# A change to a kernel

A Trainium2 kernel in raw Bass. Each change is traced through the code before it is run; then its result is given, and at the end why.

## The inputs

From the reference program:

~~~python
kernel_name = 'mk_prb_d1_jaxref_r4_4b6281'
~~~

The reference program's inputs, by name, type and shape:

~~~text
L0_attn_hidden_states: float32 [1, 2048, 512]
L0_attn_in_proj_w: float32 [2048, 512]
L0_attn_conv_w: float32 [1024, 4]
L0_attn_conv_b: float32 [1024]
L0_attn_x_proj_w: float32 [64, 1024]
L0_attn_dt_proj_w: float32 [1024, 32]
L0_attn_dt_proj_b: float32 [1024]
L0_attn_A: float32 [1024, 16]
L0_attn_D: float32 [1024]
L0_attn_out_proj_w: float32 [512, 1024]
L0_ffn_gate_w: float32 [64, 512]
L0_ffn_w_gate: float32 [64, 512, 352]
L0_ffn_w_up: float32 [64, 512, 352]
L0_ffn_w_down: float32 [64, 352, 512]
L0_ffn_sw_gate: float32 [512, 704]
L0_ffn_sw_up: float32 [512, 704]
L0_ffn_sw_down: float32 [704, 512]
~~~

## The kernel

This version passes the check below. Parts that the changes do not touch are left out, as marked.

~~~python
from contextlib import ExitStack
import concourse.bass as bass
from concourse import mybir
F32 = mybir.dt.float32
I32 = mybir.dt.int32
U32 = mybir.dt.uint32
F32R = mybir.dt.float32r
ALU = mybir.AluOpType
ACT = mybir.ActivationFunctionType
AX = mybir.AxisListType.X
P = 128
T, H = 2048, 512
KH = H // P
CH = 512
NCH = T // CH
TJ = CH // P
DI, NS, RANK, TAPS = 1024, 16, 32, 4
ND = DI // P
STEPS = NCH * ND
E, TOPK, CAP, I = 64, 6, 64, 352
NP = E // 2
ISH = 704
NI = (ISH + P - 1) // P
ITAIL = ISH - (NI - 1) * P
IK = [(0, 128), (128, 128), (256, 96)]
XS = H + E
ROWS = T + CAP
GS = 2
NG = NS // GS
EPS = 1e-5
HD = P // 2
JD = 4
BTC = JD * NS
# ... lines 34 to 36 left out
NBUF = 4
assert NP == STEPS
def stage1(nc, io, keep):
    with ExitStack() as ctx:
        def sb(name, shape, dt=F32):
            return ctx.enter_context(nc.sbuf_tensor(name, shape, dt))
        def ps(name, shape):
            return ctx.enter_context(nc.psum_tensor(name, shape, F32))
        def sem(name):
            return ctx.enter_context(nc.semaphore(name))
        ssm, ident, gidx, sidx = keep["ssm"], keep["ident"], keep["gidx"], keep["sidx"]
# ... lines 48 to 54 stand in the diff
        cw = sb("conv_w", [P, ND, TAPS])
        cb = sb("conv_b", [P, ND])
        stats = sb("ln_stats", [P, TJ, 6])
        mv = sb("ln_mean_var", [P, TJ, 2])
        vare = sb("ln_var_eps", [P, TJ])
# ... lines 60 to 66 stand in the diff
        sm = sb("exp_sum", [P, TJ])
        rs = sb("exp_rsum", [P, TJ])
        m8 = sb("top8", [P, TJ, 8])
        ix = sb("top8_index", [P, TJ, 8], U32)
        ixf = sb("top8_index_f", [P, TJ, 8])
        eioi = sb("expert_iota_i", [P, TJ, E], I32)
        eio = sb("expert_iota", [P, TJ, E])
        tioi = sb("token_rank_i", [P, NCH * TJ], I32)
# ... lines 75 to 81 stand in the diff
        lst = sb("slot_rank", [E, CAP])
        lt1 = sb("slot_tmp1", [E, CAP])
        lt2 = sb("slot_tmp2", [E, CAP])
        lidx = sb("slot_token", [E, CAP])
        lid2 = sb("slot_token_pairs", [NP, 2 * CAP])
        xr = sb("conv_in", [P, ND, CH + TAPS - 1])
        xt = sb("conv_out", [P, ND, CH])
# ... lines 89 to 95 stand in the diff
        pV = pS[0:E, :]
        pL_gather = pIn[0][:, 0:NP]
        pL_scatter = pIn[1][0:CAP, 0:E]
        s_x, s_w = sem("x_loaded"), sem("weights_loaded")
        s_const, s_ident = sem("constants_set"), sem("identity_set")
        s_var, s_rstd, s_xn = sem("var_ready"), sem("rstd_ready"), sem("xn_ready")
        s_xT, s_xnT = sem("xT_in_psum"), sem("xnT_ready")
        s_lps, s_lT, s_lg = sem("logitsT_in_psum"), sem("logitsT_ready"), sem("logits_in_psum")
        s_sh, s_ex, s_sc = sem("shift_ready"), sem("exp_ready"), sem("scores_ready")
        s_val, s_vps, s_V, s_list = sem("rank_ready"), sem("rankT_in_psum"), sem("rankT_ready"), sem("chunk_searched")
        s_in, s_acc, s_conv, s_xt = sem("in_proj_in_psum"), sem("conv_first_tap"), sem("conv_done"), sem("conv_out_ready")
        s_sps, s_ssm = sem("ssm_in_psum"), sem("ssm_ready")
        s_xns, s_xts, s_bcs = sem("xn_stored"), sem("xt_stored"), sem("bc_stored")
        s_whi, s_wlo, s_xhi, s_xlo = (sem(f"{n}_in_ready") for n in ("w_hi", "w_lo", "x_hi", "x_lo"))
        s_win = [sem(f"w_in_loaded{n}") for n in range(3)]
# ... lines 111 to 117 stand in the diff
        for d in range(2, ND):
# ... lines 119 to 125 stand in the diff
        @block.sync
        def _(sp):
            def load_x(c):
                if c > 0:
                    sp.wait_ge(s_x, 16 * c)
                sp.dma_start(x[:, TJ * c:TJ * c + TJ, :], io["x"][c * CH:(c + 1) * CH, :].rearrange("(j p) h -> p j h", p=P)).then_inc(s_x, 16)
            load_x(0)
            sp.dma_start(wgate[:, :, :], io["w_router"]).then_inc(s_w, 16)
            sp.dma_start(wxp[:, :, :], io["w_x_proj"]).then_inc(s_w, 16)
            sp.dma_start(cw[:, :, :], io["conv_w"]).then_inc(s_w, 16)
            sp.dma_start(cb[:, :], io["conv_b"]).then_inc(s_w, 16)
            for n in range(3):
                sp.dma_start(win[:, w_cut[n]:w_cut[n + 1], :], io["w_in"][:, w_cut[n]:w_cut[n + 1], :]).then_inc(s_win[n], 16)
            for c in range(1, NCH):
# ... lines 140 to 195 stand in the diff
            pool.memset(ident[:, :], 0.0).then_inc(s_ident, 1)
            pool.memset(mhalf[:, :], -0.5).then_inc(s_const, 1)
            pool.wait_ge(s_ident, 1)
            pool.affine_select(out=ident[:, :], in_=ident[:, :], compare_op=ALU.not_equal, fill=1.0, base=0,
                               pattern=[[-1, P]], channel_multiplier=1).then_inc(s_ident, 1)
# ... lines 201 to 213 stand in the diff
            def w_lo(c, n):
                half, d = order[n]
# ... lines 216 to 236 stand in the diff
            dve.memset(V[:, :], 0.0).then_inc(s_dve, 1)
            dve.wait_ge(s_const, 4)
# ... lines 239 to 300 stand in the diff
                chain(dve.reciprocal(rs[:, :], sm[:, :]))
# ... lines 302 to 315 stand in the diff
                                            ixf[:, :, k:k + 1].to_broadcast([P, TJ, E]), ALU.is_equal))
                settled()
                chain(dve.tensor_reduce(chosen[:, :, :].rearrange("p j e -> p (j e)"),
# ... lines 319 to 347 stand in the diff
            dve.tensor_copy(gidx[:, 0:NP], pL_gather).then_inc(s_idx, 1)
            dve.tensor_copy(gidx[:, NP:], pL_gather[:, 0:1]).then_inc(s_idx, 1)
            dve.tensor_copy(sidx[:, 1:], pL_scatter).then_inc(s_idx, 1)
            dve.tensor_copy(sidx[:, 0:1], pL_scatter[:, 0:1]).then_inc(s_idx, 1)
            dve.wait_ge(s_idx, 4)
# ... lines 353 to 489 stand in the diff
def stage2(nc, io, keep):
    with ExitStack() as ctx:
        def sb(name, shape, dt=F32):
            return ctx.enter_context(nc.sbuf_tensor(name, shape, dt))
        def ps(name, shape):
            return ctx.enter_context(nc.psum_tensor(name, shape, F32))
        def sem(name):
            return ctx.enter_context(nc.semaphore(name))
        ident, sel, gidx, sidx = keep["ident"], keep["sel"], keep["gidx"], keep["sidx"]
        diag, Cb, A, Dp, dtb = keep["diag"], keep["C"], keep["A"], keep["D"], keep["dt_b"]
        tile_in, BT, load_C, load_xT = keep["tile_in"], keep["BT"], keep["load_C"], keep["load_xT"]
        wdt, ts, xa = tile_in.wdt, tile_in.ts, tile_in.xa
        s_par, s_xa, s_wdt, s_diag, s_C = keep["s_par"], tile_in.s_xa, tile_in.s_wdt, keep["s_diag"], keep["s_C"]
        wg, wu, s_wg, s_wu = tile_in.wg, tile_in.wu, tile_in.s_wg, tile_in.s_wu
        gb, yo, si = (keep[n] for n in ("gated", "expert_y", "scatter_rows"))
        s_gst, s_sa, s_sb = keep["s_gst"], keep["s_sa"], keep["s_sb"]
        wd = sb("w_down_pair", [P, 2, len(IK), H])
        xs, sz = sb("xt_for_skip", [P, CH]), sb("silu_gate_tile", [P, CH])
# ... lines 508 to 510 left out
        dtxT = sb("dt_x_T", [P, 2, JD * P])
# ... lines 512 to 514 left out
        carry = sb("state_carry", [P, ND + STEPS, NS])
        xg = sb("tokens_of_pair", [P, 2, XS])
        xgT = sb("tokens_T", [P, KH, P])
# ... lines 518 to 537 left out
        s_xTps, s_xT, s_gps, s_ups, s_sg, s_hh, s_hTps, s_hT, s_yps, s_yo = (
# ... lines 539 to 541 left out
        s_past = sem("wait_passed2")
# ... lines 543 to 546 left out
        def _(sp):
            sp.sem_inc(s_gst, 32)
            sp.sem_inc(s_xs, 32)
            def load_wd(i):
                for m, (at, k) in enumerate(IK):
                    sp.dma_start(wd[0:k, :, m, :], io["w_down"][i][:, at:at + k, :].rearrange("a p h -> p a h")).then_inc(s_wd, 16)
# ... lines 553 to 555 left out
            for i in range(STEPS):
# ... lines 557 to 560 left out
                else:
                    sp.sem_inc(s_wdt[i % 2], 32)
# ... lines 563 to 575 left out
                else:
                    sp.sem_inc(s_xa, 16)
                sp.wait_ge(s_g, i + 1)
                sp.dma_start(xs[:, :], io["xt_d"][i]).then_inc(s_xs, 16)
                sp.dma_start(sz[:, :], io["sz_d"][i]).then_inc(s_xs, 16)
# ... lines 581 to 584 left out
                else:
                    sp.dma_start(wu[:, :, :, :].rearrange("p a k i -> p (a k i)"), io["sw_up"]).then_inc(keep["s_w3"], 16)
                sp.wait_ge(s_yps, i + 2)
                load_wd(i + 1)
            sp.wait_ge(s_g, STEPS + 1)
            sp.dma_start(io["g_d"][STEPS], gb[:, 1, :]).then_inc(s_gst, 16)
            sp.wait_ge(s_dtr, 32 * (STEPS + 1))
        @block.gpsimd
        def _(pool):
# ... lines 594 to 596 left out
            pool.iota(si[:, :, :], [[0, 2], [0, 2]], base=T, channel_multiplier=1).then_inc(s_si, 1)
            pool.wait_ge(s_yz, 1)
            for half in range(2):
                own = slice(half * CAP // 2, (half + 1) * CAP // 2)
                pool.dma_start(io["moe_a"][T:ROWS, :][own, :], yo[own, 0, :]).then_inc(s_sa, 16)
                pool.dma_start(io["moe_b"][T:ROWS, :][own, :], yo[own, 0, :]).then_inc(s_sb, 16)
            def gather(n, u):
                pool.tensor_copy(gi[:, u:u + 1], gidx[:, n:n + 1] if isinstance(n, int) else gidx[:, bass.ds(n, 1)]).then_inc(s_gi, 1)
                pool.wait_ge(s_gi, n + 1)
                pool.sem_inc(s_past, 1)
                pool.indirect_dma_start(xg[:, u, :], None, io["xn_d"],
                                        bass.IndirectOffsetOnAxis(ap=gi[:, u:u + 1].bitcast(U32), axis=0)).then_inc(s_xg[u], 16)
            def scatter(n, u, last=False):
# ... lines 610 to 612 left out
                if not last:
                    for a in range(2):
                        at = n + NP * a
# ... lines 616 to 644 left out
        def _(dve):
# ... lines 646 to 662 left out
            def gate(n, u):
# ... lines 664 to 907 left out
def stage3(nc, io, keep):
    with ExitStack() as ctx:
        def sb(name, shape, dt=F32):
            return ctx.enter_context(nc.sbuf_tensor(name, shape, dt))
        def ps(name, shape):
            return ctx.enter_context(nc.psum_tensor(name, shape, F32))
        def sem(name):
            return ctx.enter_context(nc.semaphore(name))
        xT = keep["C"]
        swg, swu = (w[:, :, :, :].rearrange("p a k i -> p (a k i)").rearrange("p (k i) -> p k i", i=ISH)
                    for w in (keep["tile_in"].wg, keep["tile_in"].wu))
# ... lines 919 to 922 left out
        wp = [sb(f"sw_parts_{n}", [P, 2, 2, KH, P], F32R) for n in ("hi", "lo")]
# ... lines 924 to 932 left out
        s_w, s_gc, s_xc = sem("weights3_loaded"), sem("gated_loaded"), sem("residuals_loaded")
        s_gu, s_sg, s_hs, s_o = sem("shared_gu_in_psum"), sem("shared_silu_ready"), sem("shared_h_ready"), sem("out_in_psum")
        s_xhi, s_xlo = sem("x_hi_ready"), sem("x_lo_ready")
        s_whi, s_wlo = sem("shared_w_hi_ready"), sem("shared_w_lo_ready")
        kp = [sb(f"out_parts_{n}", [P, 2, 2, CH], F32R) for n in ("hi", "lo")]
        s_khi, s_klo, s_kused = sem("out_hi_ready"), sem("out_lo_ready"), sem("out_parts_used")
        s_past = sem("wait_passed3")
# ... lines 940 to 945 left out
        rows = [min(P, ISH - m * P) for m in range(NI)]
        NK = ND + NI
        tiles = [(gc[:, d, :], wo[:, d, :], P) for d in range(ND)] + [(hs[0:n, m, :], swd[m][0:n, :], n) for m, n in enumerate(rows)]
# ... lines 949 to 976 left out
        def _(pool):
            pool.sem_inc(s_base, 1)
            def residuals(c):
# ... lines 980 to 982 left out
                own = slice(TJ * c, TJ * c + TJ) if isinstance(c, int) else bass.ds(TJ * c, TJ)
# ... lines 984 to 990 left out
        def _(dve):
# ... lines 992 to 995 left out
            def w_lo(tile, m):
                for a, w in enumerate((swg, swu)):
                    dve.wait_ge(s_whi, 2 * tile + (a + 1))
                    dve.tensor_tensor(wp[1][:, m % 2, a, :, 0:rows[m]], w[:, :, m * P:m * P + rows[m]],
                                      wp[0][:, m % 2, a, :, 0:rows[m]], ALU.subtract).then_inc(s_wlo, 1)
# ... lines 1001 to 1025 left out
        def _(act):
            def x_hi(c):
                own = slice(0, KH) if isinstance(c, int) else bass.ds(KH * c, KH)
# ... lines 1029 to 1034 left out
            def w_hi(m):
                for a, w in enumerate((swg, swu)):
                    act.activation(wp[0][:, m % 2, a, :, 0:rows[m]], w[:, :, m * P:m * P + rows[m]], ACT.Copy).then_inc(s_whi, 1)
            w_hi(0)
            w_hi(1)
            def silus(c):
                for m, n in enumerate(rows):
                    act.wait_ge(s_gu, NI * c + (m + 1))
                    act.wait_ge(s_hs, NI * c + (m + 1))
                    act.activation(sg[0:n, m % 2, :], pG[m % 2][0:n, :], ACT.Silu).then_inc(s_sg, 1)
# ... lines 1045 to 1047 left out
            def k_hi(c, k):
# ... lines 1049 to 1053 left out
                for a, src in enumerate(tiles[k][:2]):
                    act.activation(kp[0][0:tiles[k][2], k % 2, a, :], src, ACT.Copy).then_inc(s_khi, 1)
            act.wait_ge(s_w, 16 * (NI + 1))
            act.wait_ge(keep["s_sa"], 16 * (STEPS + 4))
            act.wait_ge(keep["s_sb"], 16 * (STEPS + 4))
# ... lines 1059 to 1068 left out
        def _(pe):
            pe.sem_inc(s_kused, 2)
            with pe.Fori(0, NCH) as c:
                pe.wait_ge(s_xlo, c + 1)
                pe.sem_inc(s_past, 1)
                for m, n in enumerate(rows):
                    pe.wait_ge(s_wlo, 2 * NI * c + (2 * m + 2))
                    pe.wait_ge(s_hs, NI * c + (m + 1))
                    pe.sem_inc(s_past, 1)
                    for pX, a in ((pG, 0), (pU, 1)):
                        parts = [(w, x, k) for w, x in ((1, xhi), (0, xlo), (0, xhi)) for k in range(KH)]
# ... lines 1080 to 1084 left out
                for k in range(NK):
                    pe.wait_ge(s_klo, 2 * NK * c + (2 * k + 2))
                    pe.sem_inc(s_past, 1)
# ... lines 1088 to 1095 left out
class TileInputs:
    def __init__(self, nc, io, ctx):
        sb = lambda name, shape: ctx.enter_context(nc.sbuf_tensor(name, shape, F32))
        self.io = io
# ... lines 1100 to 1103 left out
        self.wu = sb("w_up_pair", [P, 2, KH, I])
        self.s_wg = ctx.enter_context(nc.semaphore("w_gate_loaded"))
        self.s_wu = ctx.enter_context(nc.semaphore("w_up_loaded"))
        self.s_xa = ctx.enter_context(nc.semaphore("xt_for_dtx_loaded"))
        self.s_wdt = [ctx.enter_context(nc.semaphore(f"dt_operands_loaded{u}")) for u in range(2)]
    def load_xa(self, sp, i):
        sp.dma_start(self.xa[:, :], self.io["xt_d"][i]).then_inc(self.s_xa, 16)
    def load_gate(self, sp, i):
        sp.dma_start(self.wg[:, :, :, :], self.io["w_gate"].rearrange("n a (p k) i -> n p a k i", k=KH)[i]).then_inc(self.s_wg, 16)
    def load_up(self, sp, i):
        sp.dma_start(self.wu[:, :, :, :], self.io["w_up"].rearrange("n a (p k) i -> n p a k i", k=KH)[i]).then_inc(self.s_wu, 16)
    def load_dt(self, sp, i):
        u = i % 2
        sp.dma_start(self.wdt[:, u, :], self.io["w_dt"][i % ND]).then_inc(self.s_wdt[u], 16)
        sp.dma_start(self.ts[:, u, :], self.io["ts_d"][i // ND]).then_inc(self.s_wdt[u], 16)
def layer_kernel(nc, io):
    with ExitStack() as ctx:
        sb = lambda name, shape, dt=F32: ctx.enter_context(nc.sbuf_tensor(name, shape, dt))
        sem = lambda name: ctx.enter_context(nc.semaphore(name))
        keep = {
            "ident": sb("identity", [P, P]),
            "sel": sb("sum_over_parity", [P, HD]),
            "BT": sb("B_by_token", [P, (NCH + 1) * BTC]),
            "gidx": sb("gather_lists", [P, NP + 1], I32),
            "sidx": sb("scatter_lists", [CAP, E + 1], I32),
            "diag": sb("B_diagonals", [P, 2 * ND, CH]),
            "C": sb("C_bcast", [P, 2 * ND, CH]),
            "A": sb("A_par", [P, ND, NS]),
            "D": sb("D_par", [P, 2 * ND]),
            "dt_b": sb("dt_bias", [P, ND + 1]),
            "tile_in": TileInputs(nc, io, ctx),
            "s_sel": sem("sum_weights_set"),
            "s_par": sem("params_loaded"),
# ... lines 1137 to 1144 left out
        def load_C(sp, c, a):
            at, own = ND * (c % 2) + a, slice(c * CH, c * CH + CH)
            for p in range(2):
                row = NS + ND * p + a
                sp.dma_start(keep["C"][p * HD:p * HD + HD, at, :], io["bc_d"][row:row + 1, own].to_broadcast([HD, CH])).then_inc(keep["s_C"], 16)
        def load_xT(sp, c):
# ... lines 1151 to 1157 stand in the diff
            "expert_y": sb("expert_y", [P, 2, H]),
            "scatter_rows": sb("scatter_rows", [CAP, 2, 2], I32),
        })
        stage2(nc, io, keep)
        stage3(nc, io, keep)
def kernel(**inputs):
# ... lines 1164 to 1169 left out
    wdt = np.ascontiguousarray(v["dt_proj_w"].T.reshape(RANK, ND, P).transpose(1, 0, 2))
    col = lambda a: np.ascontiguousarray(a.reshape(ND, P).T)
# ... lines 1172 to 1174 left out
    by_parity = [xpw[:RANK]] + [xpw[RANK + at + p:RANK + at + NS:2] for at in (0, NS) for p in range(2)]
    arrays = {
        "x": v["hidden_states"].reshape(T, H),
        "w_in": tiled(wi.T).reshape(P, KH, 2 * ND, P).transpose(0, 2, 1, 3).reshape(P, 2 * ND, KH * P),
        "conv_w": tiled(v["conv_w"]),
        "conv_b": col(v["conv_b"]),
        "w_x_proj": tiled(np.concatenate(by_parity).T),
        "w_dt": wdt,
        "dt_b": np.concatenate([dtb, dtb[:, :1]], axis=1),
        "A": v["A"].reshape(ND, 2, P // 2, NS // 4, 2, 2).transpose(5, 2, 0, 3, 1, 4).reshape(P, ND, NS),
        "D": np.concatenate([col(v["D"])] * 2, axis=1),
        "w_out": tiled(v["out_proj_w"].T),
        "w_router": tiled(v["gate_w"].T),
# ... lines 1188 to 1193 left out
    io = {k: nc.dram_tensor(f"in_{k}", a.shape, F32, kind="ExternalInput").ap() for k, a in arrays.items()}
# ... lines 1195 to 1197 left out
        io[name] = nc.dram_tensor(name, shape, F32, kind="Internal").ap()
# ... lines 1199 to 1202 left out
~~~

## The check

Each version is built for the chip and then run in the instruction-level simulator with its race detector on. The run must end, and the outputs must be finite and agree with the reference within bounds. A version can fail by a data race, a semaphore race, a deadlock, NaN or inf, wrong values, a read of memory that it has not written, or a refusal by the build. The simulator fills memory that was never written with NaN and refuses most reads of bytes that still belong to an earlier tile. The race detector takes semaphore waits and drains, with what follows from them, as order. Queue order serves between TensorE's matmuls and transposes, except in the row-tile case below; on another engine it does not order a compute instruction's write after an earlier compute instruction's read, whatever the distance. It also counts as data races, when nothing orders them, two engines on one PSUM bank and 32-partition quadrant, reads included; two matmuls from different row tiles of one tiling mode into one bank and quadrant; and two Pool instructions in which different Q7 cores both read or both write the same 16 partitions, the cores being counted from each operand's start partition. A wait on an engine's compute instruction covers its earlier compute instructions. Most reads of SBUF or PSUM bytes last written under another tensor's name are refused, padding included.

## Change 1, to the kernel above

~~~diff
--- before.py
+++ after.py
@@ -48,7 +48,7 @@
         x, win, tile_in = keep["diag"], keep["C"], keep["tile_in"]
         sel, BT, diag = keep["sel"], keep["BT"], keep["diag"]
         wp = [sb(f"w_in_parts_{n}", [P, 2, KH * P], F32R) for n in ("hi", "lo")]
-        xp = [sb(f"xT_parts_{n}", [P, KH, CH], F32R) for n in ("hi", "lo")]
+        xp = [sb(f"xT_parts_{n}", [P, 2, KH, CH], F32R) for n in ("hi", "lo")]
         xnT = sb("xn_T", [P, KH, CH])
         wgate = sb("w_router", [P, KH, E])
         wxp = sb("w_x_proj", [P, ND, E])
@@ -60,7 +60,7 @@
         mhalf = sb("minus_half", [P, TJ])
         rstd = sb("ln_rstd", [P, TJ])
         xs = sb("xn_scores", [P, TJ, XS])
-        lT = sb("logits_T", [E, CH])
+        lT = sb("logits_T", [2 * E, CH // 2])
         mx = sb("logit_max", [P, TJ])
         sh = sb("logit_shift", [P, TJ, E])
         ex = sb("logit_exp", [P, TJ, E])
@@ -75,7 +75,7 @@
         tio = sb("token_rank", [P, NCH * TJ])
         sioi = sb("slot_iota_i", [E, CAP], I32)
         sio = sb("slot_iota", [E, CAP])
-        eq = sb("chosen_k", [P, TOPK, TJ * E])
+        eq = tile_in.wu[:, :, :, :].rearrange("p a k i -> p (a k i)")[:, 0:TOPK * TJ * E].rearrange("p (k n) -> p k n", k=TOPK)
         chosen = sb("chosen", [P, TJ, E])
         val = sb("rank_if_chosen", [P, TJ, E])
         V = sb("rank_candidates", [E, CAP + CH])
@@ -89,7 +89,7 @@
         zero = sb("zeros", [P, XS])
         sz = sb("silu_gate", [P, 2, CH])
         pT = ps("p_xT", [P, KH, CH])
-        pL = ps("p_logits_ssm", [E, CH])
+        pL = ps("p_logits_ssm", [2 * E, CH])
         pIn = [ps(f"p_in{b}", [P, CH]) for b in range(2)]
         pS = ps("p_small", [P, CH])
         lg = pS[:, 0:TJ * E].rearrange("p (j e) -> p j e", j=TJ)
@@ -111,7 +111,6 @@
         s_zps, s_sz, s_szs = sem("gate_in_psum"), sem("silu_gate_ready"), [sem(f"silu_gate_stored{b}") for b in range(2)]
         s_z, s_zd = sem("zeros_set"), sem("zeros_stored")
         s_dve, s_halo = sem("vector_chain"), sem("halo_moved")
-        s_past = sem("wait_passed")
         s_lid, s_lps2, s_idx = sem("lists_ready"), sem("lists_in_psum"), sem("lists_stored")
         s_xTs, s_btps, s_bt = sem("xnT_stored"), sem("BT_in_psum"), sem("BT_ready")
         order = [("x", 0), ("x", 1)]
@@ -119,7 +118,7 @@
             order += [("x", d)] + ([("gate", d - 2)] if d - 2 < ND // 2 else [])
         order += [("gate", d) for d in range(ND // 2, ND)]
         w_cut = (0, ND // 2, ND + ND // 2, 2 * ND)
-        LATE = 2
+        LATE, RSTD_AT, RANKS_AT, RANKS_TURN, X_TURN, PER_CHUNK = 2, 10, 6, 9, 12, (T // P) // (NCH - 1)
         bank = {tile: n % 2 for n, tile in enumerate(order)}
         xn_v = io["xn_d"][0:T, :].rearrange("(c j p) h -> c p j h", p=P, j=TJ)
         block = ctx.enter_context(nc.Block())
@@ -140,56 +139,54 @@
                 load_x(c)
             sp.wait_ge(s_z, 1)
             sp.dma_start(io["xn_d"][T:ROWS, :], zero[0:CAP, :]).then_inc(s_zd, 16)
-            def clear_sums(rows):
+            def clear_sums(n):
+                rows = slice(n * P, (n + 1) * P)
                 sp.dma_start(io["moe_a"][rows, :], zero[:, 0:H]).then_inc(s_zd, 16)
                 sp.dma_start(io["moe_b"][rows, :], zero[:, 0:H]).then_inc(s_zd, 16)
-            per = (T // P) // (NCH - 1)
-            for n in range(per * (NCH - 1), T // P):
-                clear_sums(slice(n * P, (n + 1) * P))
-            for b in range(2):
-                sp.sem_inc(s_szs[b], 16)
-            def chunk(c, last=False):
-                def store_gates(tiles):
-                    for d in tiles:
-                        sp.wait_ge(s_sz, ND * c + (ND + d + 1))
-                        sp.dma_start(io["sz_d"][ND * c + d], sz[:, d % 2, :]).then_inc(s_szs[d % 2], 16)
-                def own(at, n):
-                    return slice(c * CH + at, c * CH + at + n) if last else bass.ds(c * CH + at, n)
+            def store_gates(c, tiles):
+                for d in tiles:
+                    sp.wait_ge(s_sz, ND * c + d + 1)
+                    sp.dma_start(io["sz_d"][ND * c + d], sz[:, d % 2, :]).then_inc(s_szs[d % 2], 16)
+            for c in range(NCH):
                 sp.wait_ge(s_xnT, c + 1)
                 sp.dma_start(io["xnT_d"][c], xnT[:, :, :]).then_inc(s_xTs, 16)
                 sp.wait_ge(s_sc, c + 1)
                 sp.dma_start(xn_v[c], xs[:, :, :]).then_inc(s_xns, 16)
-                store_gates(range(ND // 2))
+                store_gates(c, range(ND // 2))
                 sp.wait_ge(s_xt, ND * c + ND)
                 sp.dma_start(io["xt_d"][0:STEPS].rearrange("(c d) p t -> c p d t", d=ND)[c], xt[:, :, :]).then_inc(s_xts, 16)
-                store_gates(range(ND // 2, ND - LATE))
-                if last:
+                store_gates(c, range(ND // 2, ND - LATE))
+                if c == NCH - 1:
                     for a in range(ND):
                         keep["load_C"](sp, 0, a)
                     tile_in.load_gate(sp, 0)
                     tile_in.load_up(sp, 0)
                 sp.wait_ge(s_ssm, c + 1)
-                sp.dma_start(io["ts_d"][c], ssm[0:RANK, :]).then_inc(s_bcs, 16)
-                sp.dma_start(io["bc_d"][:, own(0, CH)], ssm[RANK:E, :]).then_inc(s_bcs, 16)
-                store_gates(range(ND - LATE, ND))
-            with sp.Fori(0, NCH - 1) as c:
-                chunk(c)
-                for n in range(per):
-                    clear_sums(bass.ds(c * (per * P) + n * P, P))
-            sp.dma_start(keep["A"][:, :, :], io["A"]).then_inc(keep["s_par"], 16)
-            sp.dma_start(keep["D"][:, :], io["D"]).then_inc(keep["s_par"], 16)
-            sp.dma_start(keep["dt_b"][:, :], io["dt_b"]).then_inc(keep["s_par"], 16)
-            tile_in.load_dt(sp, 0)
-            tile_in.load_xa(sp, 0)
-            tile_in.load_dt(sp, 1)
-            chunk(NCH - 1, last=True)
+                for h in range(2):
+                    own = slice(c * CH + h * CH // 2, c * CH + (h + 1) * CH // 2)
+                    sp.dma_start(io["ts_d"][c][:, h * CH // 2:(h + 1) * CH // 2], ssm[E * h:E * h + RANK, :]).then_inc(s_bcs, 16)
+                    sp.dma_start(io["bc_d"][:, own], ssm[E * h + RANK:E * h + E, :]).then_inc(s_bcs, 16)
+                store_gates(c, range(ND - LATE, ND))
+                if c < NCH - 1:
+                    for n in range(c * PER_CHUNK, (c + 1) * PER_CHUNK):
+                        clear_sums(n)
+                if c == 0:
+                    for n in range((NCH - 1) * PER_CHUNK, T // P):
+                        clear_sums(n)
+                if c == NCH - 2:
+                    sp.dma_start(keep["A"][:, :, :], io["A"]).then_inc(keep["s_par"], 16)
+                    sp.dma_start(keep["D"][:, :], io["D"]).then_inc(keep["s_par"], 16)
+                    sp.dma_start(keep["dt_b"][:, :], io["dt_b"]).then_inc(keep["s_par"], 16)
+                    tile_in.load_dt(sp, 0)
+                    tile_in.load_xa(sp, 0)
+                    tile_in.load_dt(sp, 1)
             for b in range(2):
-                sp.wait_ge(s_szs[b], 16 * (STEPS // 2 + 1))
+                sp.wait_ge(s_szs[b], 16 * STEPS // 2)
             sp.wait_ge(s_zd, 16 * (1 + 2 * T // P))
-            sp.wait_ge(s_xns, 16 * (NCH + 1))
-            sp.wait_ge(s_xts, 16 * (NCH + 1))
-            sp.wait_ge(s_xTs, 16 * (NCH + 1))
-            sp.wait_ge(s_bcs, 32 * NCH)
+            sp.wait_ge(s_xns, 16 * NCH)
+            sp.wait_ge(s_xts, 16 * NCH)
+            sp.wait_ge(s_xTs, 16 * NCH)
+            sp.wait_ge(s_bcs, 64 * NCH)
         @block.gpsimd
         def _(pool):
             pool.memset(zero[:, :], 0.0).then_inc(s_z, 1)
@@ -201,13 +198,9 @@
             pool.iota(eioi[:, :, :], [[0, TJ], [1, E]], base=0, channel_multiplier=0).then_inc(s_const, 1)
             pool.iota(tioi[:, :], [[-P, NCH * TJ]], base=T, channel_multiplier=-1).then_inc(s_const, 1)
             pool.iota(sioi[:, :], [[1, CAP]], base=0, channel_multiplier=0).then_inc(s_const, 1)
-            pool.sem_inc(s_xns, 16)
-            pool.sem_inc(s_xts, 16)
-            pool.sem_inc(s_xTs, 16)
             pool.memset(BT[:, NCH * BTC:], 0.0).then_inc(keep["s_sel"], 1)
             pool.wait_ge(s_const, 1)
             pool.wait_ge(s_ident, 2)
-            pool.tensor_tensor(sel[:, :], ident[:, 0:P // 2], ident[:, P // 2:P], ALU.add).then_inc(keep["s_sel"], 1)
             def rstds(c):
                 pool.wait_ge(s_var, c + 1)
                 pool.tensor_tensor(rstd[:, :], vare[:, :], mhalf[:, :], ALU.pow).then_inc(s_rstd, 1)
@@ -216,21 +209,26 @@
                 tile = d if half == "x" else ND + d
                 pool.wait_ge(s_whi, 2 * ND * c + (n + 1))
                 pool.tensor_tensor(wp[1][:, n % 2, :], win[:, tile, :], wp[0][:, n % 2, :], ALU.subtract).then_inc(s_wlo, 1)
-            rstds(0)
-            with pool.Fori(0, NCH - 1) as c:
-                for n in range(2 * ND):
-                    w_lo(c, n)
-                    if n == 2 * ND - 3:
-                        rstds(c + 1)
+            def x_lo(c):
+                pool.wait_ge(s_xhi, c + 1)
+                pool.tensor_tensor(xp[1][:, c % 2, :, :], xnT[:, :, :], xp[0][:, c % 2, :, :], ALU.subtract).then_inc(s_xlo, 1)
             def first_diagonals(k):
-                pool.wait_ge(s_bt, 2)
+                pool.wait_ge(s_bt, 1)
                 pool.wait_ge(s_xn, 2 * TJ)
                 pool.tensor_tensor(diag[:, k, :].rearrange("p (a r) -> p a r", a=ND), sel[:, :].unsqueeze(1).to_broadcast([P, ND, HD]),
                                    BT[:, k * ND:k * ND + ND].unsqueeze(2).to_broadcast([P, ND, HD]), ALU.mult).then_inc(keep["s_diag"], 1)
-            for n in range(2 * ND):
-                w_lo(NCH - 1, n)
-                if 2 <= n < 2 + ND:
-                    first_diagonals(n - 2)
+            rstds(0)
+            pool.tensor_tensor(sel[:, :], ident[:, 0:P // 2], ident[:, P // 2:P], ALU.add).then_inc(keep["s_sel"], 1)
+            pool.wait_ge(keep["s_sel"], 2)
+            for c in range(NCH):
+                for n in range(2 * ND):
+                    w_lo(c, n)
+                    if c < NCH - 1 and n == RSTD_AT:
+                        rstds(c + 1)
+                    if c == NCH - 1 and 2 <= n < 2 + ND:
+                        first_diagonals(n - 2)
+                if c < NCH - 1:
+                    x_lo(c + 1)
         @block.vector
         def _(dve):
             dve.memset(xr[:, :, CH:CH + TAPS - 1], 0.0).then_inc(s_conv, ND)
@@ -239,62 +237,43 @@
             dve.tensor_copy(eio[:, :, :], eioi[:, :, :]).then_inc(s_dve, 1)
             dve.tensor_copy(tio[:, :], tioi[:, :]).then_inc(s_dve, 1)
             dve.tensor_copy(sio[:, :], sioi[:, :]).then_inc(s_dve, 1)
-            PRE, PER = 4, 2 * (CAP // 8) - 1 + TJ + TJ + 1 + 1 + 1 + TJ + TJ + 1 + TOPK + 1 + ND * (TAPS - 2)
-            def search(part, settled, chain, last=False):
-                rounds = range(CAP // 8)[2 * part - 2:2 * part] if part else ()
-                if part == 0:
-                    dve.wait_ge(s_V, NCH + 1 if last else c + 1)
-                    dve.sem_inc(s_past, 1)
-                for r in rounds:
-                    settled(apart=True)
-                    chain(dve.max(lst[:, 8 * r:8 * r + 8], V[:, :]))
-                    settled(apart=True)
-                    if r < CAP // 8 - 1:
-                        chain(dve.match_replace(V[:, :], lst[:, 8 * r:8 * r + 8], V[:, :], -1.0))
-                if part == ND - 3 and not last:
-                    settled()
-                    dve.tensor_copy(V[:, 0:CAP], lst[:, :]).then_inc(s_list, 1)
-            with dve.Fori(0, NCH) as c:
-                done = [0]
-                def chain(ins):
-                    done[0] += 1
-                    return ins.then_inc(s_dve, 1)
-                def settled(apart=False):
-                    dve.wait_ge(s_dve, PER * c + (PRE + done[0]))
-                    if apart:
-                        dve.sem_inc(s_past, 1)
-                settled()
+            done = [4]
+            def chain(ins):
+                done[0] += 1
+                return ins.then_inc(s_dve, 1)
+            def settled():
+                dve.wait_ge(s_dve, done[0])
+            def ln_stats(c):
                 dve.wait_ge(s_x, 16 * c + 16)
                 for j in range(TJ):
-                    chain(dve.bn_stats(stats[:, j, :], x[:, bass.ds(c * TJ + j, 1), :].rearrange("p a h -> p (a h)")))
-                settled(apart=True)
+                    chain(dve.bn_stats(stats[:, j, :], x[:, c * TJ + j, :]))
+                settled()
                 for j in range(TJ):
                     chain(dve.bn_aggr(mv[:, j, :], stats[:, j, :]))
                 settled()
                 dve.tensor_scalar(vare[:, :], mv[:, :, 1], EPS, None, ALU.add).then_inc(s_var, 1)
+            def ln_norm(c):
                 dve.wait_ge(s_rstd, c + 1)
-                dve.wait_ge(s_xns, 16 * c + 16)
+                if c > 0:
+                    dve.wait_ge(s_xns, 16 * c)
                 for j in range(TJ):
-                    dve.tensor_scalar(xs[:, j, 0:H], x[:, bass.ds(c * TJ + j, 1), :].rearrange("p a h -> p (a h)"),
+                    dve.tensor_scalar(xs[:, j, 0:H], x[:, c * TJ + j, :],
                                       mv[:, j, 0:1], rstd[:, j:j + 1], ALU.subtract, ALU.mult).then_inc(s_xn, 1)
-                dve.wait_ge(s_xhi, c + 1)
-                dve.tensor_tensor(xp[1][:, :, :], xnT[:, :, :], xp[0][:, :, :], ALU.subtract).then_inc(s_xlo, 1)
-                def conv(d):
-                    for k in range(TAPS - 1):
-                        if k == 0:
-                            dve.wait_ge(s_acc, ND * c + d + 1)
-                        else:
-                            settled()
-                        ins = dve.scalar_tensor_tensor(xt[:, d, :], xr[:, d, k:k + CH], cw[:, d, k:k + 1],
-                                                       xt[:, d, :], ALU.mult, ALU.add)
-                        ins.then_inc(s_conv, 1) if k == TAPS - 2 else chain(ins)
-                conv(0)
-                conv(1)
+            def conv(c, d):
+                for k in range(TAPS - 1):
+                    if k == 0:
+                        dve.wait_ge(s_acc, ND * c + d + 1)
+                    else:
+                        settled()
+                    ins = dve.scalar_tensor_tensor(xt[:, d, :], xr[:, d, k:k + CH], cw[:, d, k:k + 1],
+                                                   xt[:, d, :], ALU.mult, ALU.add)
+                    ins.then_inc(s_conv, 1) if k == TAPS - 2 else chain(ins)
+            def softmax_shift(c):
                 dve.wait_ge(s_lg, c + 1)
                 chain(dve.tensor_reduce(mx[:, :], lg, AX, ALU.max))
                 settled()
                 dve.tensor_tensor(sh[:, :, :], lg, mx[:, :].unsqueeze(2).to_broadcast([P, TJ, E]), ALU.subtract).then_inc(s_sh, 1)
-                conv(2)
+            def scores(c):
                 dve.wait_ge(s_ex, c + 1)
                 chain(dve.tensor_reduce(sm[:, :], ex[:, :, :], AX, ALU.add))
                 settled()
@@ -302,14 +281,14 @@
                 settled()
                 dve.tensor_tensor(xs[:, :, H:XS], ex[:, :, :], rs[:, :].unsqueeze(2).to_broadcast([P, TJ, E]), ALU.mult).then_inc(s_sc, 1)
                 dve.wait_ge(s_sc, c + 1)
-                dve.sem_inc(s_past, 1)
                 for j in range(TJ):
                     chain(dve.max(m8[:, j, :], xs[:, j, H:XS]))
-                settled(apart=True)
+                settled()
                 for j in range(TJ):
                     chain(dve.max_index(ix[:, j, :], m8[:, j, :], xs[:, j, H:XS]))
                 settled()
                 chain(dve.tensor_copy(ixf[:, :, :], ix[:, :, :]))
+            def ranks(c):
                 settled()
                 for k in range(TOPK):
                     chain(dve.tensor_tensor(eq[:, k, :].rearrange("p (j e) -> p j e", j=TJ), eio[:, :, :],
@@ -319,29 +298,48 @@
                                         eq[:, :, :].rearrange("p k n -> p n k"), AX, ALU.add))
                 settled()
                 dve.tensor_tensor(val[:, :, :], chosen[:, :, :],
-                                  tio[:, bass.ds(c * TJ, TJ)].unsqueeze(2).to_broadcast([P, TJ, E]), ALU.mult).then_inc(s_val, 1)
-                search(0, settled, chain)
-                for d in range(3, ND):
-                    conv(d)
-                    search(d - 2, settled, chain)
-                assert done[0] == PER, (done[0], PER)
-            base, n = PRE + PER * NCH, 0
-            def count(ins):
-                nonlocal n
-                n += 1
-                return ins.then_inc(s_dve, 1)
-            def own():
-                dve.wait_ge(s_dve, base + n)
-            own()
-            for part in range(ND - 2):
-                search(part, lambda apart=False: own(), count, last=True)
-            own()
-            dve.tensor_tensor(lt1[:, :], lst[:, :], sio[:, :], ALU.add).then_inc(s_dve, 1)
-            dve.wait_ge(s_dve, base + n + 1)
-            dve.scalar_tensor_tensor(lt2[:, :], lst[:, :], 0.0, lt1[:, :], ALU.is_gt, ALU.mult).then_inc(s_dve, 1)
-            dve.wait_ge(s_dve, base + n + 2)
-            dve.scalar_tensor_tensor(lidx[:, :], sio[:, :], float(T), lt2[:, :], ALU.add, ALU.subtract).then_inc(s_dve, 1)
-            dve.wait_ge(s_dve, base + n + 3)
+                                  tio[:, c * TJ:c * TJ + TJ].unsqueeze(2).to_broadcast([P, TJ, E]), ALU.mult).then_inc(s_val, 1)
+            def search(c, part):
+                if part == 0:
+                    dve.wait_ge(s_V, c + 1)
+                for r in (2 * part, 2 * part + 1):
+                    settled()
+                    chain(dve.max(lst[:, 8 * r:8 * r + 8], V[:, :]))
+                    settled()
+                    if r < CAP // 8 - 1:
+                        chain(dve.match_replace(V[:, :], lst[:, 8 * r:8 * r + 8], V[:, :], -1.0))
+                if part == CAP // 16 - 1 and c < NCH - 1:
+                    settled()
+                    dve.tensor_copy(V[:, 0:CAP], lst[:, :]).then_inc(s_list, 1)
+            settled()
+            ln_stats(0)
+            ln_norm(0)
+            dve.wait_ge(s_xhi, 1)
+            dve.tensor_tensor(xp[1][:, 0, :, :], xnT[:, :, :], xp[0][:, 0, :, :], ALU.subtract).then_inc(s_xlo, 1)
+            for c in range(NCH):
+                conv(c, 0)
+                softmax_shift(c)
+                conv(c, 1)
+                scores(c)
+                conv(c, 2)
+                ranks(c)
+                if c < NCH - 1:
+                    ln_stats(c + 1)
+                conv(c, 3)
+                if c < NCH - 1:
+                    ln_norm(c + 1)
+                conv(c, 4)
+                for part in range(3):
+                    search(c, part)
+                    conv(c, 5 + part)
+                search(c, 3)
+            settled()
+            chain(dve.tensor_tensor(lt1[:, :], lst[:, :], sio[:, :], ALU.add))
+            settled()
+            chain(dve.scalar_tensor_tensor(lt2[:, :], lst[:, :], 0.0, lt1[:, :], ALU.is_gt, ALU.mult))
+            settled()
+            chain(dve.scalar_tensor_tensor(lidx[:, :], sio[:, :], float(T), lt2[:, :], ALU.add, ALU.subtract))
+            settled()
             dve.tensor_copy(lid2[:, 0:CAP], lidx[0:NP, :]).then_inc(s_lid, 1)
             dve.tensor_copy(lid2[:, CAP:2 * CAP], lidx[NP:E, :]).then_inc(s_lid, 1)
             dve.wait_ge(s_lps2, 1)
@@ -353,137 +351,147 @@
         @block.scalar
         def _(act):
             act.wait_ge(s_w, 64)
-            act.sem_inc(s_V, 1)
-            act.sem_inc(s_sz, ND)
-            act.sem_inc(s_bt, 1)
-            def w_hi(n):
-                half, d = order[n % (2 * ND)]
+            def w_hi(c, n):
+                c, n = (c, n) if n < 2 * ND else (c + 1, n - 2 * ND)
+                if c == NCH:
+                    return
+                half, d = order[n]
                 tile = d if half == "x" else ND + d
-                if n < 2 * ND:
+                if c == 0:
                     act.wait_ge(s_win[sum(tile >= w_cut[m] for m in (1, 2))], 16)
-                    act.sem_inc(s_past, 1)
                 act.activation(wp[0][:, n % 2, :], win[:, tile, :], ACT.Copy).then_inc(s_whi, 1)
-            w_hi(0)
-            w_hi(1)
-            def chunk(c, last=False):
+            def take_xT(c):
+                act.wait_ge(s_xT, c + 1)
+                if c > 0:
+                    act.wait_ge(s_xTs, 16 * c)
+                act.activation(xnT[:, :, :], pT[:, :, :], ACT.Copy).then_inc(s_xnT, 1)
+                act.activation(xp[0][:, c % 2, :, :], pT[:, :, :], ACT.Copy).then_inc(s_xhi, 1)
+            def first_tap(c, d):
+                act.wait_ge(s_in, ND * c + (d + 1))
+                w_hi(c, order.index(("x", d)) + 2)
+                act.activation(xr[:, d, TAPS - 1:], pIn[bank["x", d]][:, :], ACT.Copy)
+                act.activation(xt[:, d, :], pIn[bank["x", d]][:, :], ACT.Identity, bias=cb[:, d:d + 1],
+                               scale=cw[:, d, TAPS - 1:TAPS]).then_inc(s_acc, 1)
+            def silu(c, d):
+                act.wait_ge(s_conv, ND * c + (ND + d + 1))
+                act.activation(xt[:, d, :], xt[:, d, :], ACT.Silu).then_inc(s_xt, 1)
+            def silu_gate(c, d):
+                act.wait_ge(s_zps, ND * c + (d + 1))
+                w_hi(c, order.index(("gate", d)) + 2)
+                if ND * c + d >= 2:
+                    act.wait_ge(s_szs[d % 2], 8 * ND * c + 16 * (d // 2))
+                act.activation(sz[:, d % 2, :], pIn[bank["gate", d]][:, :], ACT.Silu).then_inc(s_sz, 1)
+            w_hi(0, 0)
+            w_hi(0, 1)
+            take_xT(0)
+            for c in range(NCH):
                 act.wait_ge(s_conv, ND * c + ND)
                 act.activation(xr[:, :, 0:TAPS - 1], xr[:, :, CH:CH + TAPS - 1], ACT.Copy).then_inc(s_halo, 1)
-                act.wait_ge(s_xT, c + 1)
-                act.wait_ge(s_xTs, 16 * c + 16)
-                act.activation(xnT[:, :, :], pT[:, :, :], ACT.Copy).then_inc(s_xnT, 1)
-                act.activation(xp[0][:, :, :], pT[:, :, :], ACT.Copy).then_inc(s_xhi, 1)
                 act.wait_ge(s_lps, c + 1)
-                act.activation(lT[:, :], pL[:, :], ACT.Copy).then_inc(s_lT, 1)
+                act.activation(lT[:, :], pL[:, 0:CH // 2], ACT.Copy).then_inc(s_lT, 1)
                 act.wait_ge(s_halo, c + 1)
-                act.wait_ge(s_xts, 16 * c + 16)
-                def first_tap(d):
-                    act.wait_ge(s_in, ND * c + (d + 1))
-                    act.sem_inc(s_past, 1)
-                    w_hi(order.index(("x", d)) + 2)
-                    act.activation(xr[:, d, TAPS - 1:], pIn[bank["x", d]][:, :], ACT.Copy)
-                    act.activation(xt[:, d, :], pIn[bank["x", d]][:, :], ACT.Identity, bias=cb[:, d:d + 1],
-                                   scale=cw[:, d, TAPS - 1:TAPS]).then_inc(s_acc, 1)
-                def silu(d):
-                    act.wait_ge(s_conv, ND * c + (ND + d + 1))
-                    act.activation(xt[:, d, :], xt[:, d, :], ACT.Silu).then_inc(s_xt, 1)
-                def silu_gate(d):
-                    act.wait_ge(s_zps, ND * c + (d + 1))
-                    act.sem_inc(s_past, 1)
-                    if not (last and d >= ND - 2):
-                        w_hi(order.index(("gate", d)) + 2)
-                    act.wait_ge(s_szs[d % 2], 8 * ND * c + 16 * (d // 2 + 1))
-                    act.activation(sz[:, d % 2, :], pIn[bank["gate", d]][:, :], ACT.Silu).then_inc(s_sz, 1)
-                first_tap(0)
-                first_tap(1)
+                if c > 0:
+                    act.wait_ge(s_xts, 16 * c)
+                first_tap(c, 0)
+                first_tap(c, 1)
                 for d in range(2, ND):
-                    silu(d - 2)
-                    first_tap(d)
+                    silu(c, d - 2)
+                    first_tap(c, d)
                     if d == 2:
                         act.wait_ge(s_sh, c + 1)
                         act.activation(ex[:, :, :], sh[:, :, :], ACT.Exp).then_inc(s_ex, 1)
                     if d - 2 < ND // 2:
-                        silu_gate(d - 2)
-                silu(ND - 2)
-                silu_gate(ND // 2)
-                silu(ND - 1)
-                silu_gate(ND // 2 + 1)
-                act.wait_ge(s_vps, c + 1)
-                act.wait_ge(s_list, c + 1)
-                act.activation(V[:, CAP:], pV, ACT.Copy).then_inc(s_V, 1)
+                        silu_gate(c, d - 2)
+                    if d == RANKS_AT:
+                        act.wait_ge(s_vps, c + 1)
+                        if c > 0:
+                            act.wait_ge(s_list, c)
+                        act.activation(V[:, CAP:], pV, ACT.Copy).then_inc(s_V, 1)
+                silu(c, ND - 2)
+                silu_gate(c, ND // 2)
+                silu(c, ND - 1)
+                if c < NCH - 1:
+                    take_xT(c + 1)
+                silu_gate(c, ND // 2 + 1)
                 act.wait_ge(s_sps, c + 1)
-                act.activation(ssm[:, :], pL[:, :], ACT.Copy).then_inc(s_ssm, 1)
+                if c > 0:
+                    act.wait_ge(s_bcs, 64 * c)
+                act.activation(ssm[:, :], pL[:, 0:CH // 2], ACT.Copy).then_inc(s_ssm, 1)
                 for d in range(ND - LATE, ND):
-                    silu_gate(d)
+                    silu_gate(c, d)
                 act.wait_ge(s_btps, c + 1)
-                own = slice(c * BTC, c * BTC + BTC) if last else bass.ds(c * BTC, BTC)
-                act.sem_inc(s_past, 1)
-                act.activation(BT[:, own].rearrange("p (j n) -> p j n", j=JD),
+                act.activation(BT[:, c * BTC:c * BTC + BTC].rearrange("p (j n) -> p j n", j=JD),
                                pS[:, 0:JD * E].rearrange("p (j e) -> p j e", j=JD)[:, :, RANK:RANK + NS], ACT.Copy).then_inc(s_bt, 1)
-            with act.Fori(0, NCH - 1) as c:
-                chunk(c)
-            chunk(NCH - 1, last=True)
         @block.tensor
         def _(pe):
             pe.wait_ge(s_ident, 2)
-            with pe.Fori(0, NCH) as c:
+            def turn_x(c):
+                if c > 0:
+                    pe.wait_ge(s_xhi, c)
                 for j in range(TJ):
                     pe.wait_ge(s_xn, TJ * c + (j + 1))
                     for k in range(KH):
                         ins = pe.transpose(pT[:, k, j * P:(j + 1) * P], xs[:, j, k * P:(k + 1) * P], ident[:, :])
                 ins.then_inc(s_xT, 1)
-                pe.wait_ge(s_w, 64)
+            def token_halves(c, w, src, kinds, s_each, s_done):
+                for k in range(kinds):
+                    if s_each is not None:
+                        pe.wait_ge(s_each, kinds * c + (k + 1))
+                    for h in range(2):
+                        ins = pe.matmul(pL[E * h:E * h + E, 0:CH // 2], w[:, k, :], src[:, k, h * CH // 2:(h + 1) * CH // 2],
+                                        start=k == 0, stop=k == kinds - 1, skip_group_check=True)
+                ins.then_inc(s_done, 1)
+            def in_proj(c, n):
+                half, d = order[n]
+                if 2 * ND * c + n >= 2:
+                    was, e = order[n - 2]
+                    pe.wait_ge(s_sz if was == "gate" else s_acc, ND * (c if n >= 2 else c - 1) + (e + 1))
+                pe.wait_ge(s_wlo, 2 * ND * c + (n + 1))
+                parts = [(p, q, k) for p, q in ((1, 0), (0, 1), (0, 0)) for k in range(KH)]
+                for at, (p, q, k) in enumerate(parts):
+                    ins = pe.matmul(pIn[n % 2][:, :], wp[p][:, n % 2, k * P:(k + 1) * P], xp[q][:, c % 2, k, :],
+                                    start=at == 0, stop=at == len(parts) - 1)
+                ins.then_inc(s_in if half == "x" else s_zps, 1)
+            turn_x(0)
+            pe.wait_ge(s_w, 64)
+            for c in range(NCH):
                 pe.wait_ge(s_xnT, c + 1)
-                pe.sem_inc(s_past, 1)
-                for k in range(KH):
-                    ins = pe.matmul(pL[:, :], wgate[:, k, :], xnT[:, k, :], start=k == 0, stop=k == KH - 1)
-                ins.then_inc(s_lps, 1)
-                def in_proj(d, half="x"):
-                    n = order.index((half, d))
-                    was, e = order[n - 2]
-                    if was == "gate":
-                        pe.wait_ge(s_sz, ND * c + (e + 1 if n < 2 else ND + e + 1))
-                    else:
-                        pe.wait_ge(s_acc, ND * c + (e + 1))
-                    pe.wait_ge(s_wlo, 2 * ND * c + (n + 1))
-                    pe.sem_inc(s_past, 1)
-                    parts = [(p, q, k) for p, q in ((1, 0), (0, 1), (0, 0)) for k in range(KH)]
-                    for at, (p, q, k) in enumerate(parts):
-                        ins = pe.matmul(pIn[n % 2][:, :], wp[p][:, n % 2, k * P:(k + 1) * P], xp[q][:, k, :],
-                                        start=at == 0, stop=at == len(parts) - 1)
-                    ins.then_inc(s_in if half == "x" else s_zps, 1)
+                if c > 0:
+                    pe.wait_ge(s_ssm, c)
+                token_halves(c, wgate, xnT, KH, None, s_lps)
                 pe.wait_ge(s_xlo, c + 1)
-                in_proj(0)
-                in_proj(1)
+                in_proj(c, 0)
                 pe.wait_ge(s_lT, c + 1)
-                pe.wait_ge(s_bt, c + 1)
-                pe.sem_inc(s_past, 1)
+                if c > 0:
+                    pe.wait_ge(s_bt, c)
                 for j in range(TJ):
-                    ins = pe.transpose(lg[:, j, :], lT[:, j * P:(j + 1) * P], ident[0:E, 0:E])
+                    r = slice(E * (j // 2), E * (j // 2) + E)
+                    ins = pe.transpose(lg[:, j, :], lT[r, (j % 2) * P:(j % 2 + 1) * P], ident[r, r])
                 ins.then_inc(s_lg, 1)
-                for half, d in order[2:-LATE]:
-                    in_proj(d, half)
+                for n in range(1, RANKS_TURN):
+                    in_proj(c, n)
                 pe.wait_ge(s_val, c + 1)
-                pe.sem_inc(s_past, 1)
                 for j in range(TJ):
                     ins = pe.transpose(pV[:, j * P:(j + 1) * P], val[:, j, :], ident[:, :])
                 ins.then_inc(s_vps, 1)
-                for d in range(ND):
-                    pe.wait_ge(s_xt, ND * c + (d + 1))
-                    pe.sem_inc(s_past, 1)
-                    ins = pe.matmul(pL[:, :], wxp[:, d, :], xt[:, d, :], start=d == 0, stop=d == ND - 1)
-                ins.then_inc(s_sps, 1)
-                for half, d in order[-LATE:]:
-                    in_proj(d, half)
-                pe.wait_ge(s_V, c + 2)
+                for n in range(RANKS_TURN, X_TURN):
+                    in_proj(c, n)
+                if c < NCH - 1:
+                    turn_x(c + 1)
+                for n in range(X_TURN, 2 * ND - LATE):
+                    in_proj(c, n)
+                token_halves(c, wxp, xt, ND, s_xt, s_sps)
+                for n in range(2 * ND - LATE, 2 * ND):
+                    in_proj(c, n)
+                pe.wait_ge(s_V, c + 1)
                 pe.wait_ge(s_ssm, c + 1)
-                pe.sem_inc(s_past, 1)
                 for j in range(JD):
-                    for half in range(2):
-                        at = half * CH // 2 + j * HD
-                        ins = pe.matmul(pS[HD * half:HD * half + HD, j * E:j * E + E], ssm[:, at:at + HD], ident[0:E, 0:E],
+                    for h in range(2):
+                        r = slice(E * h, E * h + E)
+                        ins = pe.matmul(pS[r, j * E:j * E + E], ssm[r, j * HD:j * HD + HD], ident[r, r],
                                         start=True, stop=True)
                 ins.then_inc(s_btps, 1)
-            pe.wait_ge(s_sz, ND * (NCH + 1))
+            pe.wait_ge(s_sz, ND * NCH)
             pe.wait_ge(s_lid, 2)
             pe.transpose(pL_gather, lid2[:, :], ident[0:NP, 0:NP])
             pe.transpose(pL_scatter, lidx[:, :], ident[0:E, 0:E]).then_inc(s_lps2, 1)
@@ -1151,7 +1159,7 @@
             sp.dma_start(keep["C"][:, KH * c:KH * c + KH, :], io["xnT_d"][c]).then_inc(keep["s_xT3"], 16)
         keep.update(load_C=load_C, load_xT=load_xT)
         with ExitStack() as first:
-            keep["ssm"] = first.enter_context(nc.sbuf_tensor("x_proj_out", [E, CH], F32))
+            keep["ssm"] = first.enter_context(nc.sbuf_tensor("x_proj_out", [2 * E, CH // 2], F32))
             stage1(nc, io, keep)
         keep.update({
             "gated": sb("y_gated", [P, 2, CH]),
~~~

### Trace

1. The diff, in order.
- `xp` gains a two-deep chunk dimension; `lT`, `pL` and `ssm` become `[2 * E, ...]` with token halves on partitions 0-63 and 64-127.
- `eq` becomes a view of `tile_in.wu`.
- `s_past` goes from stage 1, and turn constants arrive.
- SP: loops unrolled, preset increments dropped, `ts_d`/`bc_d` stored in two halves.
- Pool: unrolled, `x_lo` added, `rstds(c + 1)` at n = 10.
- Vector: `ln_stats`/`ln_norm` of chunk c + 1 move into chunk c.
- Scalar: `take_xT(c + 1)` moves before `silu_gate(c, 5)`, and `V` is filled at d = 6.
- TensorE: `turn_x`, `token_halves`, and halved transposes into `lg` and `pS`.

2. Does SBUF still fit? Bytes per partition:
- The kept tensors come to 68,588, the tile inputs to about 29,696 (taking wdt as 1024, ts as 4096, xa as 2048, wg and wu as 11264 each), and `ssm` to 1024: 99,308.
- wp 8192, xp 32768, xnT 8192, wgate 1024, wxp 2048 and cw/cb 160 bring it to 151,692.
- Small LN tensors 176, xs 9216, lT 1024, the softmax set 2096 and top8 384 bring it to 164,588.
- Iotas 2688, chosen/val 2048, V 2304, list tensors 1536, xr 16480, xt 16384, zero 2304 and sz 4096 bring it to 212,428.
- The limit is about 208 KiB (about 212,800). Rounding small tensors to 32 bytes adds about 180, giving roughly 212,608. It fits by about 200 bytes, with the reservation that some declarations are left out.

3. PSUM: `pT` takes 4 banks, `pL` 1, `pIn` 2, `pS` 1: eight in all, as before.

4. `eq` over `wu`: 6 * 256 = 1536 elements lie inside 2816. Could `load_up(sp, 0)` overwrite it early? SP first passes `s_xt >= 32`. That needs `silu(3, 7)`, hence `conv(3, 7)`, which follows `ranks(3)` on Vector with `settled()` waits between. The reduce over `eq` is complete by then, and the bytes keep one tensor's name.

5. Deadlock, middle trip c = 1. The order is x0 x1 x2 g0 x3 g1 x4 g2 x5 g3 x6 x7 g4 g5 g6 g7.
- Pool's `rstds(2)` sits after `w_lo(1, 10)`, whose `w_hi` is issued in `first_tap(1, 5)`. That needs in_proj n = 8, plus `silu(1, 3)`, hence conv 3, which Vector runs before `ln_norm(2)`. No cycle.
- TensorE waits for `s_val >= 2` after n = 8. Vector reaches it after conv 2.
- Scalar at d = 6 waits for `s_vps >= 2`, after `first_tap(1, 6)` (n = 10), and TensorE issued the rank transposes before n = 9.
- Vector's `search(1, 0)` waits for `s_V >= 2` before conv 5. Scalar writes V before `silu(1, 5)` at d = 7. That closes too.
- `take_xT(2)` needs `turn_x(2)`, issued after n = 11. It needs `s_xn` from `ln_norm(2)`, ahead of conv 4. Fine.
- At the last trip, `w_hi` returns when c becomes NCH, so `s_whi` ends at 64, which Pool's last wait needs.

6. Counts after the removed presets.
- `s_szs[b]`: 16 stores per parity give 256, and the final wait is 16 * 32 // 2 = 256. For c = 1, d = 2, Scalar waits for 64 + 16 = 80, five stores, the fifth being tile (1, 0), which last used that slot.
- `s_bcs`: four stores of 16 per chunk, wait 64 * NCH.
- `s_sz`: 32 at the end, matching `ND * NCH`.

7. `xp[1][:, 0]` is written by Vector, and later trips by Pool. Is slot c % 2 free at c = 2? Scalar's `take_xT(2)` writes slot 0 after TensorE's `turn_x(2)`, which follows in_proj of chunk 0 in the queue. `s_xT` covers those reads.

8. `token_halves` writes `pL[0:64, 0:256]` and `pL[64:128, 0:256]` with K = 128. Both use all rows, so there are no separate row tiles. Each half owns its quadrants, so `start` at k = 0 of one half clears only its own bits: the zero region is bank by written quadrants, as the Trainium skill's PSUM page states. The sums hold.

9. The BT matmuls: `pS[r, ...]` from `ssm[r, ...]` and `ident[r, r]`. For h = 0 the row tile starts at 0 and the output is on partitions 0-63. For h = 1 the row tile starts at 64 and the output is on partitions 64-127. The row tiles differ, but the quadrants are disjoint, so this place is clear.

10. The logits transposes look similar; are their outputs also disjoint?
`r = slice(E * (j // 2), E * (j // 2) + E)`
`pe.transpose(lg[:, j, :], lT[r, (j % 2) * P:(j % 2 + 1) * P], ident[r, r])`
- j = 0: r = 0:64, input `[64, 128]`, output `lg[:, 0, :]`, all 128 partitions, columns 0-63 of `pS`.
- j = 1: r = 0:64, output columns 64-127, all partitions.
- j = 2: r = 64:128, output columns 128-191, all partitions.
- j = 3: r = 64:128, columns 192-255.
The contraction runs over the 64 partitions of `r`, so j = 0, 1 use the row tile at 0 and j = 2, 3 the row tile at 64, both 64 rows deep with 128 output partitions: one tiling mode. All four write bank `pS` in all four quadrants.

11. Does anything stand between j = 1 and j = 2? The waits `s_lT` and `s_bt` precede the loop. Inside it there is no wait, and `.then_inc(s_lg, 1)` sits on the last transpose only. Queue order does not serve across row tiles of one tiling mode that write one bank and quadrant. The Trainium skill's PSUM page says different row tiles may not access one bank at the same time and that software must order them; it reports that such a pair in one bank and quadrant raises the collision error. Disjoint columns do not help. Before the change all four used `lT[:, ...]` on rows 0-63 with `ident[0:E, 0:E]`, a single row tile. The race is met in chunk 0, on every schedule.

12. Are the values otherwise right? `ident[64:128, 64:128]` is an identity block, and `lT` upper partitions hold tokens 256-511, matching j = 2, 3. The numbers would be correct, so the fault is purely one of order. Operand partitions 64:128 match between `lT` and `ident`, so no build rule seems broken.

13. Weighing: space is tight but appears to fit, the waits form no cycle, and the counts agree. The one fault found is the unordered pair of transposes from row tiles 0 and 64 into every quadrant of `pS`, reached in the first chunk. The forecast is a data race of the PSUM bank kind.

Verdict before the run: it fails with a data race (chance of passing: 5 in 100).

### Result

The version failed with a data race.

~~~text
PsumBankConflict: PSUM bank conflict (core 0): PE WRITE(p_small) and the earlier PE WRITE(p_small) both use PSUM bank 7, partitions 0-31, and nothing orders them: the earlier instruction is PE instruction #38 and engine PE is only synchronized with PE instructions through #24. PSUM collision: two Tensor Engine matmuls from different row tiles (stationary operands at SBUF partitions 0 and 64, tiling mode 64x128) write the same PSUM bank quadrant (partitions 0-127 and 0-127) without ordering. The PE array runs different row tiles of one tiling mode concurrently; on trn2 this is NRT error 1004 (PSUM_COLLISION) at 4 or more fp32 columns per matmul and silently wrong sums at 1-2 columns.
Prior Instruction I-1441 :  PE Matmult out=[dt.float32@p_small_set+64:[[512, 128], [1, 64]]] in=[dt.float32@identity_set:[[128, 64], [1, 64]], dt.float32@logits_T_set+128:[[256, 64], [1, 128]]] start_tensor_calc=True stop_tensor_calc=True is_transpose=True tile_size=(64, 128) tile_position=(0, 0) 
Current Instruction I-1442 :  PE Matmult out=[dt.float32@p_small_set+128:[[512, 128], [1, 64]]] in=[dt.float32@identity_set+8256:[[128, 64], [1, 64]], dt.float32@logits_T_set+16384:[[256, 64], [1, 128]]] start_tensor_calc=True stop_tensor_calc=True is_transpose=True tile_size=(64, 128) tile_position=(64, 0) 
~~~

## Trying a fix

Step 10 of the trace found this pair: instruction I-1441 is j = 1 at tile position (0, 0), I-1442 is j = 2 at (64, 0), both in bank 7. PE being synchronized only through #24 is step 11's missing wait. One repair is to put j = 1's completion before j = 2. The BT matmuls use disjoint quadrants.

~~~diff
--- before.py
+++ after.py
@@ -270,5 +270,5 @@
                     ins.then_inc(s_conv, 1) if k == TAPS - 2 else chain(ins)
             def softmax_shift(c):
-                dve.wait_ge(s_lg, c + 1)
+                dve.wait_ge(s_lg, 2 * c + 2)
                 chain(dve.tensor_reduce(mx[:, :], lg, AX, ALU.max))
                 settled()
@@ -466,4 +466,7 @@
                     pe.wait_ge(s_bt, c)
                 for j in range(TJ):
+                    if j == TJ // 2:
+                        ins.then_inc(s_lg, 1)
+                        pe.wait_ge(s_lg, 2 * c + 1)
                     r = slice(E * (j // 2), E * (j // 2) + E)
                     ins = pe.transpose(lg[:, j, :], lT[r, (j % 2) * P:(j % 2 + 1) * P], ident[r, r])
~~~

TensorE now waits for the completion of j = 1, which covers j = 0, before row tile 64 starts. `s_lg` rises twice per chunk, so Vector waits for `2 * c + 2` and reads `pS` only after j = 3. The wait counts an increment already issued, so no cycle arises, and the next chunk's increments follow `s_bt`. No space is added. The remaining risk is a later fault that the early stop hid, since chunks 1 to 3 never ran. Chance of passing: 85 in 100.

The patched version passed the check.

The run confirms that, in the simulator, the wait on the second transpose orders the two row tiles; the patched version was not run on a chip. The patch cures the fault. It gives up the overlap of the two pairs and keeps the whole change. The run tested both hunks together: the doubled count in `softmax_shift` follows from the second increment and was not tested alone.

## Why change 1 failed

The rule that decides comes from the stated check and from the Trainium skill's PSUM page: where two row tiles of one tiling mode write one bank and quadrant, queue order does not serve, so a semaphore wait or a drain has to cover the earlier matmul's completion. Before the change one row tile served all four transposes, and queue order was enough.

A chip would meet the fault too: the page measured the error at four or more columns, and each transpose writes 64.

The trace in hindsight. The forecast was right: steps 10 and 11 decided it, and both hold.

Step 2 rested on left-out shapes for `wdt` and `ts` and on a guessed rounding. The build got through, which settles that space sufficed.

The patched version, with the same buffers and turn order, settles the open doubts of steps 4 to 9 and 12 for the simulator only. The BT matmuls of step 9 stand unchanged there.

To carry over. When a change splits an operand over partition halves, list for each TensorE instruction its row tile, PSUM bank and output quadrants. Two of one tiling mode that differ in row tile but share a bank and quadrant need a completion wait or a drain between them, even with disjoint columns.
